# A change to a kernel

A Trainium2 kernel in raw Bass. Each change is traced through the code before it is run; then its result is given, and at the end why.

## The inputs

The reference program's inputs, by name, type and shape:

~~~text
L0_attn_x: float32 [2, 1024, 128]
L0_attn_Wq: float32 [128, 128]
L0_attn_Wk: float32 [128, 128]
L0_attn_Wv: float32 [128, 128]
L0_attn_Wo: float32 [128, 128]
L0_attn_Wd: float32 [1, 128]
L0_attn_bd: float32 [1]
L0_attn_out_scale: float32 [1]
L0_ffn_routers: float32 [4, 128, 16]
L0_ffn_W1: float32 [16, 128, 512]
L0_ffn_W2: float32 [16, 512, 128]
L1_attn_W_ctrl: float32 [128, 864]
L1_attn_b_ctrl: float32 [864]
L1_attn_W_block: float32 [64, 2, 2]
L1_attn_qconv_w: float32 [128, 4]
L1_attn_kconv_w: float32 [128, 4]
L1_attn_vconv_w: float32 [128, 4]
L1_attn_rms_m_w: float32 [8]
L1_attn_rms_v_w: float32 [128]
L1_attn_W_out: float32 [256, 128]
L1_attn_b_out: float32 [128]
L1_ffn_router_w: float32 [8, 128]
L1_ffn_router_b: float32 [8]
L1_ffn_expert_w: float32 [8, 128, 128]
L1_ffn_expert_b: float32 [8, 128]
~~~

## The kernel

This version passes the check below. Parts that the changes do not touch are left out, as marked.

~~~python
import math
import concourse.bass as bass
from concourse import mybir
from contextlib import ExitStack
F32 = mybir.dt.float32
BF16 = mybir.dt.bfloat16
I32 = mybir.dt.int32
ALU = mybir.AluOpType
ACT = mybir.ActivationFunctionType
AX_X = mybir.AxisListType.X
def build(nc, ins, out):
    x_in = ins["L0_attn_x"]
    B, S, D = x_in.shape
    P = 128
    N = B * S
    NT = N // P
    TB = S // P
    routers, W1, W2 = ins["L0_ffn_routers"], ins["L0_ffn_W1"], ins["L0_ffn_W2"]
    L, _, E = routers.shape
    FF = W1.shape[2]
# ... lines 21 to 23 left out
    G = 4
    NG = NT // G
# ... lines 26 to 28 left out
    E1 = ins["L1_ffn_expert_w"].shape[0]
    HD = ins["L1_attn_rms_m_w"].shape[0]
    H = D // HD
# ... lines 32 to 34 left out
    OFF = [sum(sizes[:n]) for n in range(len(sizes) + 1)]
    C = N // P
    NC = S // C
    CG = 8
# ... lines 39 to 46 stand in the diff
    y_dram = nc.dram_tensor("results", [N + NS * P, D], F32, kind="Internal")
    with ExitStack() as ctx:
        def sb(name, shape, dt=F32):
            return ctx.enter_context(nc.sbuf_tensor(name, shape, dt))
        def sem(name):
            return ctx.enter_context(nc.semaphore(name))
        PS = ctx.enter_context(nc.psum_tensor("PS", [P, 8, 512], F32))
        W1s = sb("W1s", [P, E * FF])
        W2s = sb("W2s", [P, E * FC * D])
        xres = sb("xres", [P, NT, D])
        xrow = sb("xrow", [P, NT, XW])
        xcur = xrow[:, :, 0:D]
        xT = sb("xT", [P, N])
# ... lines 60 to 62 left out
        kT = sb("kT", [P, N])
# ... lines 64 to 67 left out
        ident = sb("ident", [P, P])
# ... lines 69 to 72 left out
        after = sb("after", [P, P])
# ... lines 74 to 117 left out
        ewT = sb("ewT", [P, E1 * D])
# ... lines 119 to 123 left out
        plane_tmp = sb("plane_tmp", [P, S])
# ... lines 125 to 129 left out
        wblk = sb("wblk", [P, 4])
        nwblk = sb("nwblk", [P, 4])
# ... lines 132 to 140 left out
        perm = sb("perm", [P, P])
        seqmean = sb("seqmean", [P, B])
        eps_col = sb("eps_col", [P, 1])
        eps_kq = sb("eps_kq", [P, 1])
# ... lines 145 to 147 left out
        nstd = selbuf[:, :].rearrange("p (n m) -> p n m", n=2)
# ... lines 149 to 153 left out
        y0 = sb("y0", [P, VC + 1, 2])
        lg1 = tcmpbuf[:, :].rearrange("p (n t e) -> p n t e", n=4, e=E1)
        sel = selbuf[:, :].rearrange("p (t e) -> p t e", t=NT)
        rev1 = rev[:, E - E1:E]
        U = 2 * S
        u = [W1s[:, n * U:(n + 1) * U] for n in range(4)] + [W2s[:, n * U:(n + 1) * U] for n in range(4)]
        pre = W1s[:, 0:3 * B * (K - 1 + S)].rearrange("p (n b t) -> p n b t", n=3, b=B)
        post = [u[4], u[5], u[6]]
        sqb = u[7]
# ... lines 163 to 168 stand in the diff
        Qc = kT[:, :].rearrange("p (t h i) -> p t h i", t=C, h=H)
        Vc = vtok[:, :, :].rearrange("p t (h i) -> p t h i", h=H)
        bKc = wdec[:, :, :].rearrange("p b (t h i) -> p (b t) h i", h=H, i=HD)
        xcur_f = xrow[:, :, :].rearrange("p t d -> p (t d)")[:, 0:N]
        X = [v.rearrange("p (c h i) -> p c h i", h=H, i=HD) for v in (xcur_f, u[0])]
        tmp = u[1].rearrange("p (c h i) -> p c h i", h=H, i=HD)
        aX = u[2].rearrange("p (c h i) -> p c h i", h=H, i=HD)
        qX = [v.rearrange("p (c h i) -> p c h i", h=H, i=HD) for v in (u[3], u[7])]
        qeffT = u[4].rearrange("p (t c) -> p t c", t=C)
        olocT = swt[:, :, :].rearrange("p b (t c) -> p (b t) c", c=P)
        PT = qT[:, 0:S].rearrange("p (i c) -> p i c", i=HD)
        QT0 = kT[:, S:U]
        QT = qT[:, S:U].rearrange("p (j c) -> p j c", j=HD)
        Sall = kT[:, 0:S].rearrange("p (c j) -> p c j", j=HD)
        BD = W1s[:, 0:2 * U].rearrange("p (n b c m) -> p n b c m", n=2, b=B, c=CG)
        BDS = W1s[:, 2 * U:4 * U].rearrange("p (n b c m) -> p n b c m", n=2, b=B, c=CG)
        gate = u[5].rearrange("p (t d) -> p t d", d=D)
        vproj = u[6].rearrange("p (t d) -> p t d", d=D)
        vT = zneg
        vsq = slotbuf[:, 0:U].rearrange("p (r t) -> p r t", r=2)
        vstd, vinv = mx[:, :].rearrange("p (b t) -> p b t", b=B), first
        scaled = u[6].rearrange("p (n e o) -> p n e o", n=2, e=E1)
# ... lines 191 to 255 left out
        pa_mm = sem("pa_mm")
        pa_ev = sem("pa_ev")
        pd_mm = sem("pd_mm")
# ... lines 259 to 261 left out
        conv_done = sem("conv_done")
        post_ready = sem("post_ready")
        ang_red = sem("ang_red")
# ... lines 265 to 271 stand in the diff
        sel_ready = sem("sel_ready")
        x_new = sem("x_new")
        ax_ready = sem("ax_ready")
        r_ready = sem("r_ready")
        rT_mm = sem("rT_mm")
        rT_ev = sem("rT_ev")
        trans_mm = sem("trans_mm")
        trans_ev = sem("trans_ev")
# ... lines 280 to 285 left out
        y1_mm = sem("y1_mm")
        y1_ev = sem("y1_ev")
        ysum_mm = sem("ysum_mm")
        ysum_ev = sem("ysum_ev")
        o_ready = sem("o_ready")
        planes_ready = sem("planes_ready")
        vec_done = sem("vec_done")
        y0_ready = sem("y0_ready")
        v_ready = [sem(f"v_ready{r}") for r in range(2)]
# ... lines 295 to 301 left out
        gate_ev = sem("gate_ev")
        eb_mm = sem("eb_mm")
        eb_ev = sem("eb_ev")
# ... lines 305 to 318 left out
        TWO_PI = 2 * math.pi
        TWO_PI_HI = 6.28125
        TWO_PI_LO = TWO_PI - TWO_PI_HI
        PI_DOWN = 3.1415925
        ROUND = 1.5 * 2 ** 23
# ... lines 324 to 330 left out
        def _(sp):
            for g in range(NG):
                sp.dma_start(xres[:, g * G:(g + 1) * G, :], x_tiles[:, g * G:(g + 1) * G, :]).then_inc(ld_x[g], 16)
# ... lines 334 to 342 left out
            sp.dma_start(W1s[:, :].rearrange("d (e f) -> d e f", e=E), W1.rearrange("e d f -> d e f")).then_inc(ld_w1, 16)
# ... lines 344 to 347 left out
            def load(dst, src):
                sp.dma_start(dst, src).then_inc(ld_l1, 16)
# ... lines 350 to 354 left out
            for n, w in enumerate("kqv"):
                load(taps[:, n, :], ins[f"L1_attn_{w}conv_w"][:, :])
                part = OFF[{"q": 3, "k": 4, "v": 5}[w]]
# ... lines 358 to 372 left out
            for l in range(L):
                def load_tile(i, c):
# ... lines 375 to 379 left out
                    src = xs_tiles[l][:, bass.ds(k, 1), :].rearrange("p t d -> p (t d)") if not isinstance(k, int) \
                        else xs_tiles[l][:, k, :]
                    sp.dma_start(xring[:, r, :], src).then_inc(ld_tile[r], 16)
# ... lines 383 to 390 left out
                for g in range(NG):
                    tt = slice(g * G, (g + 1) * G)
                    sp.dma_start(xcur[:, tt, :], y_tiles[:, tt, :]).then_inc(ld_tok[g], 16)
            sp.wait_ge(pads, 1)
            for t in range(G):
                sp.dma_start(ebias[32 * t:32 * t + E1, t, :], ins["L1_ffn_expert_b"][:, :]).then_inc(ld_ebias, 16)
            out_tiles = out.rearrange("b (t p) d -> p (b t) d", p=P)
            for n, g in enumerate(ORDER):
                sp.wait_ge(x3_ready, n + 1)
                sp.dma_start(out_tiles[:, g * G:(g + 1) * G, :], xres[:, g * G:(g + 1) * G, :]).then_inc(st_out, 16)
            sp.wait_ge(st_out, 16 * NG)
        @block.gpsimd
        def _(pool):
            seq = [0]
            def step(ins_):
                seq[0] += 1
                ins_.then_inc(pool_seq, 1)
                pool.wait_ge(pool_seq, seq[0])
# ... lines 409 to 482 left out
            M4 = mpl.rearrange("p r i (c t) -> p r i c t", t=VL)
            Z3 = zneg.rearrange("p r (c t) -> p r c t", t=VL)
            def vec_step(t):
                for r in range(2):
                    seq[0] += 1
                    pool.tensor_tensor(vprod[:, r, :, :, :], M4[:, r, :, :, t].unsqueeze(2).to_broadcast([P, 2, 2, VC]),
                                       M4[:, :, :, :, t - 1], ALU.mult).then_inc(pool_seq, 1)
                step(pool.tensor_tensor(yprod[:, :, :, :], M4[:, :, :, :, t],
                                        Z3[:, :, :, t - 1].unsqueeze(1).to_broadcast([P, 2, 2, VC]), ALU.mult))
                seq[0] += 1
                pool.tensor_tensor(M4[:, :, :, :, t], vprod[:, :, 0, :, :], vprod[:, :, 1, :, :],
                                   ALU.add).then_inc(pool_seq, 1)
                step(pool.tensor_tensor(ysum[:, :, :], yprod[:, :, 0, :], yprod[:, :, 1, :], ALU.add))
                o = pool.tensor_tensor(Z3[:, :, :, t], ysum[:, :, :], Z3[:, :, :, t], ALU.subtract)
                if t < VL - 1:
# ... lines 498 to 525 stand in the diff
                pool.wait_ge(x_new, t + 1)
                if t >= 2:
                    pool.wait_ge(rT_mm, t - 1)
                pool.tensor_tensor(qX[t % 2], X[(t + 1) % 2], Qc[:, t, :, :].unsqueeze(1).to_broadcast([P, 2 * HD, H, HD]),
                                   ALU.mult).then_inc(r_ready, 1)
                if t == 0:
                    step(pool.tensor_scalar(swt[:, :, :], swt[:, :, :], 1.0, None, ALU.subtract))
                elif t == 1:
                    pool.tensor_tensor(zneg, zneg, swt[:, :, :], ALU.mult).then_inc(planes_ready, 1)
                    pool.wait_ge(planes_ready, 1)
                    step(pool.tensor_scalar(Z3[:, :, :, 0], Z3[:, :, :, 0], -1.0, None, ALU.mult))
# ... lines 537 to 548 stand in the diff
                    pool.wait_ge(corr_mm, B * CG * (g - 1))
                for b in range(B):
                    pool.wait_ge(s_ready[b], CG * (g + 1) - 1)
                    c0 = b * NC + g * CG
                    pool.tensor_tensor(BDS[:, g % 2, b, :, :].rearrange("p c (j h) -> p (c j) h", h=H),
# ... lines 554 to 569 stand in the diff
            def step(ins_):
                seq[0] += 1
                ins_.then_inc(dve_seq, 1)
                dve.wait_ge(dve_seq, seq[0])
            def norm_mean(n, g):
                tt = slice(g * G, (g + 1) * G)
# ... lines 576 to 583 left out
                dve.tensor_tensor(xcur[:, tt, :], xres[:, tt, :], stat[:, 0, tt].unsqueeze(2).to_broadcast([P, G, D]),
                                  ALU.subtract).then_inc(centred, 1)
            def norm_var(n, g):
                tt = slice(g * G, (g + 1) * G)
# ... lines 588 to 590 left out
                dve.tensor_scalar(stat[:, 1, tt], stat[:, 1, tt], 1.0 / D, 1e-5, ALU.mult, ALU.add).then_inc(ln_var, 1)
            def norm_scale(n, g):
                tt = slice(g * G, (g + 1) * G)
# ... lines 594 to 609 left out
            def route(l):
# ... lines 611 to 613 left out
                if l == 0:
                    dve.tensor_scalar(ldec[:, 0, :], lg[:, :, E], bd[:, 0:1], None, ALU.add).then_inc(dec_eps, 1)
                step(dve.tensor_reduce(mx[:, :], lg[:, :, 0:E], AX_X, ALU.max))
                dve.tensor_tensor(sh[:, :, :], lg[:, :, 0:E], mx[:, :].unsqueeze(2).to_broadcast([P, NT, E]),
                                  ALU.subtract).then_inc(shifted, 1)
# ... lines 619 to 647 left out
            def attention(b):
# ... lines 649 to 666 left out
                for g in range(TB // G):
                    dve.wait_ge(proj_mm, b * (TB // G) + g + 1)
                    tt = slice(b * TB + g * G, b * TB + (g + 1) * G)
                    dve.scalar_tensor_tensor(out=xres[:, tt, :], in0=PS[:, 6 + g, :].rearrange("p (t d) -> p t d", t=G),
                                             scalar=oscale[:, 0:1], in1=xres[:, tt, :],
                                             op0=ALU.mult, op1=ALU.add).then_inc(attn_added, 1)
            def prepare():
                dve.wait_ge(ld_l1, LD_L1)
                dve.wait_ge(consts1, 1)
                for n in range(2):
                    dve.wait_ge(pd_mm, n + 1)
                    dve.tensor_copy(ewT[:, n * 512:(n + 1) * 512], PS[:, 6 + n, :]).then_inc(pd_ev, 1)
                dve.tensor_copy(wmrow16[:, :, :], wmrow[:, :].unsqueeze(2).to_broadcast([1, HD, H])).then_inc(diag_ready, 1)
# ... lines 680 to 682 left out
                dve.wait_ge(pd_mm, 3)
# ... lines 684 to 686 left out
            def tile_dve(l, i, c):
                k = i * R + c
                at = l * NS
                if c < NS:
# ... lines 691 to 693 left out
                    dve.tensor_copy(w1st[:, c % 2, :], W1s[:, bass.ds(w, FF)]).then_inc(w1_staged, 1)
# ... lines 695 to 706 left out
            for l in range(L):
# ... lines 708 to 711 left out
                if l == 0:
                    dve.wait_ge(dec_sig, 1)
                    dve.tensor_scalar(ldec[:, 1, :], ldec[:, 1, :], 1e-8, None, ALU.add).then_inc(dec_eps, 1)
# ... lines 715 to 728 left out
            job = [3]
            def bank():
                dve.wait_ge(pd_mm, job[0] + 1)
                job[0] += 1
                return PS[:, 6 + (job[0] - 1) % 2, :]
            def conv(n):
                dve.wait_ge(pa_ev, CTRL_EV[n])
                dve.wait_ge(pads, 1)
                o = post[n].rearrange("p (b t) -> p b t", b=B)
                step(dve.tensor_scalar(o, pre[:, n, :, 0:S], taps[:, n, 0:1], None, ALU.mult))
                for j in range(1, K):
                    c = dve.scalar_tensor_tensor(out=o, in0=pre[:, n, :, j:j + S], scalar=taps[:, n, j:j + 1], in1=o,
                                                 op0=ALU.mult, op1=ALU.add)
                    if j < K - 1:
                        step(c)
# ... lines 744 to 764 stand in the diff
            dve.wait_ge(pd_ev, job[0])
            step(dve.tensor_reduce(mx[:, :], lg1[:, 0, :, :], AX_X, ALU.max))
            dve.tensor_tensor(lg1[:, 1, :, :], lg1[:, 0, :, :], mx[:, :].unsqueeze(2).to_broadcast([P, NT, E1]),
                              ALU.subtract).then_inc(sh1, 1)
            dve.wait_ge(sh1, 1)
            step(dve.scalar_tensor_tensor(out=lg1[:, 3, :, :], in0=lg1[:, 1, :, :], scalar=0.0,
                                          in1=rev1.unsqueeze(1).to_broadcast([P, NT, E1]),
# ... lines 772 to 784 left out
            dve.wait_ge(pa_ev, PA_ALL)
            def expert_sum(g):
                tt = slice(g * G, (g + 1) * G)
                dve.wait_ge(ysum_mm, (g + 1) * G)
                dve.tensor_tensor(xres[:, tt, :], xres[:, tt, :], PS[:, 6 + g % 2, :].rearrange("p (t d) -> p t d", t=G),
                                  ALU.add).then_inc(ysum_ev, 1)
            for t in range(C):
# ... lines 792 to 796 left out
                step(dve.tensor_tensor(tmp, pred[:, :, :].unsqueeze(3).to_broadcast([P, 2 * HD, H, HD]),
                                       bKc[:, t, :, :].unsqueeze(1).to_broadcast([P, 2 * HD, H, HD]), ALU.mult))
                if t >= G + 2 and t % G == 2:
                    expert_sum(t // G - 1)
                dve.wait_ge(ax_ready, t + 1)
                if t >= 2:
                    dve.wait_ge(r_ready, t - 1)
                dve.tensor_tensor(xn, aX, tmp, ALU.subtract).then_inc(x_new, 1)
# ... lines 805 to 816 stand in the diff
                                  PT[:, :, b * NC:b * NC + CG].rearrange("p i c -> p c i").unsqueeze(3).to_broadcast([P, CG, HD, H]),
                                  headof[:, :].unsqueeze(1).unsqueeze(1).to_broadcast([P, CG, HD, H]),
# ... lines 819 to 827 stand in the diff
                                             in1=y0[:, c + 1, :], op0=ALU.mult, op1=ALU.add)
                if c < VC - 1:
                    step(o)
                else:
                    o.then_inc(y0_ready, 1)
                    dve.wait_ge(y0_ready, 1)
            def vec_final(n):
                t4 = sinp.rearrange("p (c t) -> p c t", t=VL)
                if n % 2 == 0:
                    step(dve.tensor_tensor(t4, M4[:, 1, n // 2, :, :],
                                           y0[:, 0:VC, n // 2].unsqueeze(2).to_broadcast([P, VC, VL]), ALU.mult))
                elif n == 1:
                    step(dve.tensor_tensor(Z3[:, 1, :, :], Z3[:, 1, :, :], t4, ALU.add))
                else:
                    dve.tensor_tensor(Z3[:, 1, :, :], Z3[:, 1, :, :], t4, ALU.add).then_inc(v_ready[1], 1)
            dve.wait_ge(trans_ev, 6)
# ... lines 844 to 846 left out
            for c in range(1, NC - 1):
                for b in range(B):
# ... lines 849 to 858 stand in the diff
            g = NC // CG - 1
            dve.wait_ge(corr_mm, B * CG * (g - 1))
            for b in range(B):
                dve.wait_ge(s_ready[b], NC - 1)
                c0 = b * NC + g * CG
                dve.tensor_tensor(BDS[:, g % 2, b, :, :].rearrange("p c (j h) -> p (c j) h", h=H),
                                  Sall[:, c0:c0 + CG, :].rearrange("p c j -> p (c j)").unsqueeze(2).to_broadcast([P, CG * HD, H]),
                                  headof[:, :].unsqueeze(1).to_broadcast([P, CG * HD, H]),
                                  ALU.mult).then_inc(bds_last, 1)
            def reads(n):
                half = ORDER[n]
                dve.wait_ge(corr_mm, B * (NC // 2 if half % 2 == 0 else NC))
                src = PS[:, half, :].rearrange("p (c t) -> p c t", t=C)
                cc = slice(half * (P // NG), (half + 1) * (P // NG))
                dve.tensor_tensor(oT[:, half * 512:(half + 1) * 512].rearrange("p (c t) -> p c t", t=C), src,
                                  olocT[:, :, cc].rearrange("p t c -> p c t"), ALU.add).then_inc(o_ready, 1)
# ... lines 875 to 886 left out
            def result(n):
                half = ORDER[n]
                tt = slice(half * G, (half + 1) * G)
                dve.wait_ge(out_mm, n + 1)
                dve.wait_ge(vp_ev, NG)
                dve.wait_ge(gate_ev, NG)
# ... lines 893 to 895 left out
                dve.tensor_tensor(xres[:, tt, :], xres[:, tt, :], xcur[:, tt, :], ALU.add).then_inc(x3_ready, 1)
# ... lines 897 to 913 left out
        def _(act):
            def layernorm(n):
                for g in range(NG + 1):
# ... lines 917 to 920 left out
                    if g:
                        tt = slice((g - 1) * G, g * G)
                        act.wait_ge(ln_var, n * NG + g)
                        act.activation(stat[:, 2, tt], stat[:, 1, tt], ACT.Sqrt).then_inc(ln_std, 1)
            layernorm(0)
            def tokens_T(l):
                for g in range(NG):
                    act.wait_ge(xt_tr, l * NG + g + 1)
                    act.activation(xT[:, g * 512:(g + 1) * 512], PS[:, g % 2, :], ACT.Copy).then_inc(xt_ready, 1)
            def qkv():
                for n in range(3 * NG):
# ... lines 932 to 938 left out
                    act.activation(dst, bank, ACT.Copy).then_inc(qkv_ready, 1)
            def attention(b):
                for j in reversed(range(TB)):
# ... lines 942 to 945 left out
                    act.activation(wdec[:, n % 2, 0:w], dist[:, S - w:S], ACT.Exp,
                                   scale=ldec[:, 2, b * TB + j:b * TB + j + 1]).then_inc(decay_w, 1)
                act.wait_ge(ret_mm, (b + 1) * TB)
                for h in range(S // 512):
                    if b:
                        act.wait_ge(proj_mm, b * (TB // G))
                    act.activation(retT[:, h * 512:(h + 1) * 512], PS[:, 4 + h, :], ACT.Copy).then_inc(ret_ev, 1)
            def tile_act(l, i, c):
# ... lines 954 to 960 left out
                if c >= 2:
# ... lines 962 to 966 left out
                    act.activation(yring[:, r, :], PS[:, 4 + c % 2, 0:D], ACT.Copy,
                                   scale=slot_w[:, r:r + 1]).then_inc(y_ev, 1)
            for l in range(L):
# ... lines 970 to 972 left out
                if l == 0:
                    act.wait_ge(dec_eps, 1)
                    act.activation(ldec[:, 1, :], ldec[:, 0, :], ACT.Sigmoid).then_inc(dec_sig, 1)
# ... lines 976 to 990 left out
            job = [0]
            def evac(dst, func, **more):
                act.wait_ge(pa_mm, job[0] + 1)
                act.activation(dst, PS[:, 2 + job[0] % 4, :], func, **more).then_inc(pa_ev, 1)
                job[0] += 1
            def plane(n, dst, func):
                for h in range(S // 512):
                    evac(dst[:, h * 512:(h + 1) * 512], func, bias=pbias[:, n:n + 1])
            def ctrl(n):
                for b in range(B):
                    for h in range(S // 512):
                        a = K - 1 + h * 512
                        evac(pre[:, n, b, a:a + 512], ACT.Identity, bias=cbias[:, n:n + 1])
            def silu(n):
                act.wait_ge(conv_done, n + 1)
                act.activation(post[n], post[n], ACT.Silu).then_inc(post_ready, 1)
                act.wait_ge(post_ready, n + 1)
            def square(n):
# ... lines 1009 to 1051 stand in the diff
            act.wait_ge(sh1, 1)
            act.activation(lg1[:, 2, :, :], lg1[:, 1, :, :], ACT.Exp).then_inc(ex1, 1)
            act.wait_ge(ab_ready, 1)
            evac(selT, ACT.Copy)
            act.wait_ge(conv_done, 3)
            def reads_evac(g):
# ... lines 1058 to 1060 left out
                tt = slice(g * G, (g + 1) * G)
                act.activation(qeffT[:, tt, :].rearrange("p t c -> p (t c)"), PS[:, g % 2, :], ACT.Copy).then_inc(rT_ev, 1)
                act.activation(olocT[:, tt, :].rearrange("p t c -> p (t c)"), PS[:, 2 + g % 2, :], ACT.Copy).then_inc(rT_ev, 1)
            act.wait_ge(ab_ready, 1)
            act.wait_ge(xstate0, 1)
            def expert_scale(t):
                if t >= 2:
                    act.wait_ge(ysum_mm, t - 1)
                act.wait_ge(y1_mm, t + 1)
                act.wait_ge(sel_ready, 1)
                for e in range(E1):
                    o = act.activation(scaled[:, t % 2, e, :], PS[:, 4 + e // 4, e % 4 * D:(e % 4 + 1) * D], ACT.Copy,
                                       scale=sel[:, t, e:e + 1])
                o.then_inc(y1_ev, 1)
            for t in range(C):
                if t:
                    act.wait_ge(x_new, t)
                for h in range(H):
                    o = act.activation(aX[:, :, h, :], X[t % 2][:, :, h, :],
                                       ACT.Copy, scale=ab[:, t, h:h + 1])
                o.then_inc(ax_ready, 1)
                if t % G == 1 and t > G:
                    reads_evac(t // G - 1)
                if 2 <= t < 2 + NG:
                    g = t - 2
# ... lines 1086 to 1094 stand in the diff
            for n in range(2):
                trans_evac(n, PT[:, 4 * n:4 * n + 4, :].rearrange("p i c -> p (i c)"))
            for n in range(2):
                trans_evac(2 + n, QT0[:, n * 512:(n + 1) * 512])
# ... lines 1099 to 1101 left out
            act.wait_ge(trans_ev, 6)
# ... lines 1103 to 1111 left out
            for g in range(1, NC // CG):
# ... lines 1113 to 1119 left out
                if g == 4:
                    for r in range(2):
                        act.wait_ge(v_ready[r], 1)
                        act.wait_ge(v_ready[1 - r], 1)
                        act.activation(vsq[:, r, :], vT[:, r, :], ACT.Square).then_inc(vsq_ready, 1)
                if g == 5:
                    act.wait_ge(vms_mm, 1)
                    act.activation(vstd[:, :], PS[:, 1, 0:NT].rearrange("p (t b) -> p b t", b=B), ACT.Sqrt,
                                   bias=eps_col[:, 0:1]).then_inc(vstd_ready, 1)
# ... lines 1129 to 1136 left out
            def roots(n):
                half = ORDER[n]
                act.wait_ge(oms_mm, n + 1)
                act.activation(ostd[:, half * G * H:(half + 1) * G * H], PS[:, 4 + n % 2, 0:G * H], ACT.Sqrt,
                               bias=eps_col[:, 0:1]).then_inc(ostd_ready, 1)
            def spread(n):
                half = ORDER[n]
                act.wait_ge(oinv_ready, n + 1)
                act.activation(oinvx[:, half * 512:(half + 1) * 512].rearrange("p (t j h) -> p t j h", j=HD, h=H),
                               oinv[:, half * G * H:(half + 1) * G * H].rearrange("p (t h) -> p t h", h=H)
                               .unsqueeze(2).to_broadcast([P, G, HD, H]), ACT.Copy).then_inc(oinvx_ready, 1)
# ... lines 1148 to 1160 left out
        def _(pe):
# ... lines 1162 to 1205 left out
            def attention(b):
# ... lines 1207 to 1235 left out
                for g in range(TB // G):
                    pe.wait_ge(ret_ev, b * (S // 512) + g + 1)
# ... lines 1238 to 1241 left out
            def prepare():
                pe.wait_ge(ld_l1, LD_L1)
                pe.wait_ge(pos_ready, B + 1)
                for n in range(2):
                    for e in range(4):
                        m = pe.transpose(PS[:, 6 + n, e * D:(e + 1) * D], ew_raw[:, n * 4 + e, :], ident[:, :])
                    m.then_inc(pd_mm, 1)
                pe.wait_ge(diag_ready, 1)
                pe.wait_ge(pd_ev, 1)
                pe.matmul(PS[:, 6, 0:1], wmrow16[0:1, :, :].rearrange("p i h -> p (i h)"), ident[0:1, 0:1],
                          start=True, stop=True).then_inc(pd_mm, 1)
                pe.wait_ge(pd_ev, 3)
            def tile_mm(l, i, c):
                k = i * R + c
                at = l * NS
                if c < NS:
                    pe.wait_ge(ld_tile[c % R], passed(l, i, c) * 16)
                    pe.transpose(PS[:, c % 2, 0:P], xring[:, c % R, 0:D], ident[:, :]).then_inc(x_tr, 1)
# ... lines 1260 to 1306 left out
            def abank():
                n = aj[0]
                aj[0] += 1
                if n >= 4:
                    pe.wait_ge(pa_ev, n - 3)
                return PS[:, 2 + n % 4, :]
            def dbank():
# ... lines 1314 to 1317 left out
            def plane(first_col, stride):
                for h in range(S // 512):
                    o = abank()
                    for b in range(B):
                        m = pe.matmul(o[b * 64:(b + 1) * 64, :], wc[:, first_col:first_col + 63 * stride + 1:stride],
                                      xT[:, b * S + h * 512:b * S + (h + 1) * 512], start=True, stop=True)
                    m.then_inc(pa_mm, 1)
            def ctrl(part):
                for g in range(NG):
                    pe.matmul(abank(), wc[:, OFF[part]:OFF[part + 1]], xT[:, g * 512:(g + 1) * 512],
                              start=True, stop=True).then_inc(pa_mm, 1)
            def by_step(v, t):
                return v.rearrange("p (c t) -> p t c", t=C)[:, t, :]
            def sumsq(n):
                o = abank()
                pe.wait_ge(sq_ready, n + 1)
                for t in range(C):
                    m = pe.matmul(o[:, t * H:(t + 1) * H], by_step(sqb, t), headsel[:, :], start=True, stop=True)
                m.then_inc(pa_mm, 1)
            def chunks(v, bank, done):
                for g in range(NG):
                    o = bank()
# ... lines 1340 to 1348 stand in the diff
            for t in range(C):
# ... lines 1350 to 1360 stand in the diff
                m = pe.matmul(o[:, t * E1:(t + 1) * E1], xT[:, t * P:(t + 1) * P], rw1[:, :], start=True, stop=True)
            m.then_inc(pd_mm, 1)
            pe.wait_ge(post_ready, 3)
            chunks(post[2], abank, pa_mm)
            o = abank()
            pe.wait_ge(sel_ready, 1)
            for g in range(NG):
                m = pe.transpose(o[:, g * P:(g + 1) * P], sel[:, g * G:(g + 1) * G, :].rearrange("p t e -> p (t e)"),
                                 ident[:, :])
# ... lines 1370 to 1375 stand in the diff
                if n == 0 and g >= 2:
                    pe.wait_ge(ysum_ev, g - 1)
                if n == 0 and g == 1:
                    pe.wait_ge(gate_ev, NG)
# ... lines 1380 to 1397 stand in the diff
                    for n in range(G):
                        tt = t * G + n
                        pe.matmul(PS[:, 7, n * D:(n + 1) * D], xT[:, tt * P:(tt + 1) * P], wc[:, OFF[8]:OFF[9]],
                                  start=True, stop=False)
# ... lines 1402 to 1407 stand in the diff
                        m = pe.matmul(PS[:, 2 * n + g % 2, (t % G) * P:(t % G + 1) * P],
# ... lines 1409 to 1427 stand in the diff
                    pe.wait_ge(rT_ev, 2 * (NG - 1))
                if g >= 2:
                    pe.wait_ge(eb_ev, g - 1)
                pe.matmul(PS[:, 2 * (g % 2), :], selT[:, g * P:(g + 1) * P], ebias.rearrange("p t o -> p (t o)"),
                          start=True, stop=True).then_inc(eb_mm, 1)
            def correct(b, c):
                g = c // CG
                if c == 0 and b == 0:
                    pe.wait_ge(rT_ev, 2 * NG)
                    pe.wait_ge(eb_ev, NG)
# ... lines 1438 to 1454 left out
            def vec_proj(n):
# ... lines 1456 to 1460 left out
                half = slice(b * 64, (b + 1) * 64)
                for t in range(G):
                    tb = ORDER[n] % 2 * G + t
                    for r in range(2):
# ... lines 1465 to 1478 stand in the diff
                    pe.wait_ge(bd_first, B)
                elif c % CG == 0:
                    pe.wait_ge(bd_ready, c // CG)
                for b in range(B):
                    pe.wait_ge(s_ready[b], c)
                    pe.matmul(PS[:, 4 + b, 0:HD], BD[:, (c // CG) % 2, b, c % CG, :], Sall[:, b * NC + c, :],
# ... lines 1485 to 1490 stand in the diff
                    vec_proj(c - VINV)
                if VINV + 5 <= c < VINV + 7:
                    vec_proj(c - VINV - 3)
# ... lines 1494 to 1498 left out
            def mean_squares(n):
# ... lines 1500 to 1503 left out
                for t in range(G):
                    tt = half * G + t
# ... lines 1506 to 1508 left out
            def turn(n):
# ... lines 1510 to 1513 left out
                for t in range(G):
                    tt = half * G + t
                    m = pe.transpose(PS[:, 6 + n % 2, t * P:(t + 1) * P], oinvx[:, tt * P:(tt + 1) * P], ident[:, :])
                m.then_inc(oinv_tr, 1)
            def project(n):
                half = ORDER[n]
                pe.wait_ge(m_ready, n + 1)
                for t in range(G):
                    tt = half * G + t
# ... lines 1523 to 1563 left out
~~~

## The check

Each version is built for the chip and then run in the instruction-level simulator with its race detector on. The run must end, and the outputs must be finite and agree with the reference within bounds. A version can fail by a data race, a semaphore race, a deadlock, NaN or inf, wrong values, a read of memory that it has not written, or a refusal by the build. The simulator fills memory that was never written with NaN and refuses most reads of bytes that still belong to an earlier tile. The race detector takes semaphore waits and drains, with what follows from them, as order. Queue order serves between TensorE's matmuls and transposes, except in the row-tile case below; on another engine it does not order a compute instruction's write after an earlier compute instruction's read, whatever the distance. It also counts as data races, when nothing orders them, two engines on one PSUM bank and 32-partition quadrant, reads included; two matmuls from different row tiles of one tiling mode into one bank and quadrant; and two Pool instructions in which different Q7 cores both read or both write the same 16 partitions, the cores being counted from each operand's start partition. A wait on an engine's compute instruction covers its earlier compute instructions. Most reads of SBUF or PSUM bytes last written under another tensor's name are refused, padding included.

## Change 1, to the kernel above

~~~diff
--- before.py
+++ after.py
@@ -39,8 +39,10 @@
     VL = 32
     VC = S // VL
     ORDER = (0, 2, 1, 3)
+    BIAS_AT = range(2, 2 + 2 * NG, 2)
+    VSTART = 6
     VSUM, VINV = 29, 35
-    CTRL_EV, LEN_EV = (4, 10, 19), (15, 24)
+    CTRL_EV, LEN_EV = (6, 10, 14), (19, 24)
     assert B * NC == P and B * (D // 2) == P and OFF[-1] == NCTRL
     assert D == P and (NS - PRE) % R == 0 and PRE > R
     xs_dram = [nc.dram_tensor(f"sorted_x{l}", [NS * P, XW], F32, kind="Internal") for l in range(L)]
@@ -163,6 +165,7 @@
         u0p, u1p = swt[:, 0, :], swt[:, 1, :]
         angp, kp, cosp = retT[:, :], dist[:, :], cosb[:, :]
         sinp = kp
+        cos_part = (plane_tmp[:, :], angp, W1s[:, 7 * S:8 * S], cosp)
         mpl = slotbuf[:, :].rearrange("p (r i t) -> p r i t", r=2, i=2)
         zneg = hbuf[:, :].rearrange("p (r t) -> p r t", r=2)
         Kc = qT[:, :].rearrange("p (t h i) -> p t h i", t=C, h=H)
@@ -265,7 +268,7 @@
         sincos = sem("sincos")
         cos_ready = sem("cos_ready")
         prod_ready = sem("prod_ready")
-        prod_used = sem("prod_used")
+        len_ready = sem("len_ready")
         bk_ready = sem("bk_ready")
         sh1 = sem("sh1")
         ex1 = sem("ex1")
@@ -498,28 +501,19 @@
                     step(o)
                 else:
                     o.then_inc(vec_done, 1)
-            low = mpl[:, 0, 0, :]
-            pool.wait_ge(pa_ev, 6)
-            step(pool.tensor_scalar(kp, angp, 1.0 / TWO_PI, ROUND, ALU.mult, ALU.add))
-            step(pool.tensor_scalar(kp, kp, ROUND, None, ALU.subtract))
-            for part in (TWO_PI_HI, TWO_PI_LO):
-                step(pool.tensor_scalar(low, kp, -part, None, ALU.mult))
-                step(pool.tensor_tensor(angp, angp, low, ALU.add))
-            pool.tensor_scalar(angp, angp, PI_DOWN, -PI_DOWN, ALU.min, ALU.max).then_inc(ang_red, 1)
             pool.wait_ge(sincos, 2)
             step(pool.tensor_tensor(cosp, cosp, cosp, ALU.mult))
             pool.tensor_scalar(cosp, cosp, -2.0, 1.0, ALU.mult, ALU.add).then_inc(cos_ready, 1)
+            for n in range(4):
+                r, i = n % 2, n // 2
+                pool.wait_ge(prod_ready, 2 * (n + 1))
+                pool.wait_ge(pa_ev, LEN_EV[0] - 1)
+                step(pool.tensor_tensor(mpl[:, r, i, :], mpl[:, r, i, :], cos_part[n], ALU.add))
+                step(pool.tensor_tensor(mpl[:, r, i, :], mpl[:, r, i, :], (u0p, u1p)[r], ALU.mult))
             pool.wait_ge(pd_ev, 4 + NG)
             pool.wait_ge(ab_ready, 1)
             pool.tensor_tensor(bKc, Kc, ab[:, :, H:2 * H].unsqueeze(3).to_broadcast([P, C, H, HD]),
                                ALU.mult).then_inc(bk_ready, 1)
-            for n in range(4):
-                r, i = n % 2, n // 2
-                pool.wait_ge(prod_ready, 2 * (n + 1))
-                pool.tensor_tensor(mpl[:, r, i, :], mpl[:, r, i, :], (plane_tmp[:, :], angp)[n % 2],
-                                   ALU.add).then_inc(prod_used, 1)
-                pool.wait_ge(prod_used, n + 1)
-                step(pool.tensor_tensor(mpl[:, r, i, :], mpl[:, r, i, :], (u0p, u1p)[r], ALU.mult))
             pool.wait_ge(pa_ev, LEN_EV[1] - 1)
             pool.wait_ge(pd_ev, 4 + 2 * NG)
             for t in range(C):
@@ -537,12 +531,12 @@
                 else:
                     for v in range(2 * t - 3, 2 * t - 1):
                         vec_step(v)
-            for v in range(2 * C - 3, VL):
-                vec_step(v)
             pool.wait_ge(r_ready, C)
             step(pool.memset(Sall[:, 0:1, :], 0.0))
             pool.memset(Sall[:, NC:NC + 1, :], 0.0).then_inc(s0_ready, 1)
             pool.wait_ge(s0_ready, 1)
+            for v in range(2 * C - 3, VL):
+                vec_step(v)
             t4 = angp.rearrange("p (c t) -> p c t", t=VL)
             for g in range(NC // CG - 1):
                 if g >= 2:
@@ -554,16 +548,15 @@
                                        Sall[:, c0:c0 + CG, :].rearrange("p c j -> p (c j)").unsqueeze(2).to_broadcast([P, CG * HD, H]),
                                        headof[:, :].unsqueeze(1).to_broadcast([P, CG * HD, H]),
                                        ALU.mult).then_inc(bds_ready, 1)
-                if g == 1 or g == 2:
-                    i = g - 1
+                if g == 1:
                     pool.wait_ge(y0_ready, 1)
-                    step(pool.tensor_tensor(t4, M4[:, 0, i, :, :],
-                                            y0[:, 0:VC, i].unsqueeze(2).to_broadcast([P, VC, VL]), ALU.mult))
-                    o = pool.tensor_tensor(Z3[:, 0, :, :], Z3[:, 0, :, :], t4, ALU.add)
-                    if i == 0:
-                        step(o)
-                    else:
-                        o.then_inc(v_ready[0], 1)
+                    for i in range(2):
+                        step(pool.tensor_tensor(t4, M4[:, 0, i, :, :],
+                                                y0[:, 0:VC, i].unsqueeze(2).to_broadcast([P, VC, VL]), ALU.mult))
+                        o = pool.tensor_tensor(Z3[:, 0, :, :], Z3[:, 0, :, :], t4, ALU.add)
+                        if i == 0:
+                            step(o)
+                    o.then_inc(v_ready[0], 1)
         @block.vector
         def _(dve):
             seq = [0]
@@ -744,21 +737,34 @@
                 c.then_inc(conv_done, 1)
                 dve.wait_ge(conv_done, n + 1)
             def unit(n, dst):
-                dve.wait_ge(pa_ev, LEN_EV[n])
-                step(dve.reciprocal(nstd[:, n, :], nstd[:, n, :]))
                 for g in range(NG):
                     inv = nstd[:, n, g * G * H:(g + 1) * G * H]
                     dve.tensor_tensor(dst[:, g * G:(g + 1) * G, :, :].rearrange("p t h i -> p (t h) i"),
                                       bank().rearrange("p (m i) -> p m i", i=HD),
                                       inv.unsqueeze(2).to_broadcast([P, G * H, HD]), ALU.mult).then_inc(pd_ev, 1)
                 dve.wait_ge(pd_ev, job[0])
+            dve.wait_ge(pa_ev, 2)
+            step(dve.tensor_scalar(kp, angp, 1.0 / TWO_PI, ROUND, ALU.mult, ALU.add))
+            step(dve.tensor_scalar(kp, kp, ROUND, None, ALU.subtract))
+            step(dve.scalar_tensor_tensor(out=angp, in0=kp, scalar=-TWO_PI_HI, in1=angp, op0=ALU.mult, op1=ALU.add))
+            step(dve.scalar_tensor_tensor(out=angp, in0=kp, scalar=-TWO_PI_LO, in1=angp, op0=ALU.mult, op1=ALU.add))
+            dve.tensor_scalar(angp, angp, PI_DOWN, -PI_DOWN, ALU.min, ALU.max).then_inc(ang_red, 1)
             conv(0)
-            conv(1)
             dve.tensor_tensor(abraw[:, :, :], bank().rearrange("p (t h) -> p t h", t=C),
                               abbias[:, :].unsqueeze(1).to_broadcast([P, C, 2 * H]), ALU.add).then_inc(pd_ev, 1)
             dve.wait_ge(pd_ev, job[0])
+            conv(1)
+            dve.wait_ge(cos_ready, 1)
+            for n in range(4):
+                r, i = n % 2, n // 2
+                a, w = wblk[:, 2 * i:2 * i + 1], wblk[:, 2 * i + 1:2 * i + 2]
+                dve.tensor_scalar(mpl[:, r, i, :], sinp, a if r else nwblk[:, 2 * i + 1:2 * i + 2], None,
+                                  ALU.mult).then_inc(prod_ready, 1)
+                dve.tensor_scalar(cos_part[n], cosp, w if r else a, None, ALU.mult).then_inc(prod_ready, 1)
+            conv(2)
+            dve.wait_ge(len_ready, 1)
+            step(dve.reciprocal(nstd, nstd))
             unit(0, Kc)
-            conv(2)
             unit(1, Qc)
             dve.tensor_tensor(lg1[:, 0, :, :], bank()[:, 0:NT * E1].rearrange("p (t e) -> p t e", t=NT),
                               rb1[:, :].unsqueeze(1).to_broadcast([P, NT, E1]), ALU.add).then_inc(pd_ev, 1)
@@ -805,12 +811,6 @@
                 dve.wait_ge(x_new, t + 1)
             expert_sum(NG - 1)
             dve.wait_ge(ysum_ev, NG)
-            for g in range(NG):
-                tt = slice(g * G, (g + 1) * G)
-                dve.wait_ge(eb_mm, g + 1)
-                dve.tensor_tensor(xres[:, tt, :], xres[:, tt, :], PS[:, 2 * (g % 2), :].rearrange("p (t d) -> p t d", t=G),
-                                  ALU.add).then_inc(eb_ev, 1)
-            dve.wait_ge(eb_ev, NG)
             dve.wait_ge(trans_ev, 2)
             for b in range(B):
                 dve.tensor_tensor(BD[:, 0, b, :, :].rearrange("p c (i h) -> p c i h", h=H),
@@ -819,9 +819,16 @@
                                   ALU.mult).then_inc(bd_first, 1)
             M4 = mpl.rearrange("p r i (c t) -> p r i c t", t=VL)
             Z3 = zneg.rearrange("p r (c t) -> p r c t", t=VL)
-            dve.wait_ge(vec_done, 1)
             step(dve.memset(y0[:, 0, :], 0.0))
+            def expert_bias(g):
+                tt = slice(g * G, (g + 1) * G)
+                dve.wait_ge(eb_mm, g + 1)
+                dve.tensor_tensor(xres[:, tt, :], xres[:, tt, :], PS[:, 2 * (g % 2), :].rearrange("p (t d) -> p t d", t=G),
+                                  ALU.add).then_inc(eb_ev, 1)
+                dve.wait_ge(eb_ev, g + 1)
             def vec_start(c):
+                if c == 0:
+                    dve.wait_ge(vec_done, 1)
                 step(dve.scalar_tensor_tensor(out=y0[:, c + 1, :], in0=M4[:, :, 0, c, VL - 1], scalar=y0[:, c, 0:1],
                                               in1=Z3[:, :, c, VL - 1], op0=ALU.mult, op1=ALU.add))
                 o = dve.scalar_tensor_tensor(out=y0[:, c + 1, :], in0=M4[:, :, 1, c, VL - 1], scalar=y0[:, c, 1:2],
@@ -849,10 +856,12 @@
                     dve.wait_ge(scan_mm[b], c)
                     dve.tensor_tensor(Sall[:, b * NC + c + 1, :], PS[:, 4 + b, 0:HD], QT[:, :, b * NC + c],
                                       ALU.add).then_inc(s_ready[b], 1)
-                    if 2 * (c - 1) + b < VC:
-                        vec_start(2 * (c - 1) + b)
-                if VC // 2 < c <= VC // 2 + 4:
-                    vec_final(c - VC // 2 - 1)
+                    if 0 <= 2 * (c - VSTART) + b < VC:
+                        vec_start(2 * (c - VSTART) + b)
+                if c - 1 in BIAS_AT:
+                    expert_bias(BIAS_AT.index(c - 1))
+                if 0 <= c - VSTART - VC // 2 < 4:
+                    vec_final(c - VSTART - VC // 2)
                 if c == VINV:
                     dve.wait_ge(vstd_ready, 1)
                     dve.reciprocal(vinv[:, :], mx[:, :]).then_inc(vinv_ready, 1)
@@ -1009,43 +1018,31 @@
                 if n:
                     act.wait_ge(pa_mm, LEN_EV[0])
                 act.activation(sqb, post[n], ACT.Square).then_inc(sq_ready, 1)
-            def length(n):
-                act.wait_ge(pa_mm, LEN_EV[n])
-                act.activation(nstd[:, n, :], PS[:, 2 + job[0] % 4, 0:C * H], ACT.Sqrt, bias=eps_kq[:, 0:1]).then_inc(pa_ev, 1)
+            def length2(n):
+                act.wait_ge(pa_mm, job[0] + 1)
+                act.activation(nstd[:, n, :], PS[:, 2 + job[0] % 4, 0:C * H], ACT.Copy).then_inc(pa_ev, 1)
                 job[0] += 1
-            def products(n):
-                r, i = n % 2, n // 2
-                a, w = 2 * i, 2 * i + 1
-                if n >= 2:
-                    act.wait_ge(prod_used, n - 1)
-                act.activation(mpl[:, r, i, :], sinp, ACT.Copy,
-                               scale=(wblk[:, a:a + 1] if r else nwblk[:, w:w + 1])).then_inc(prod_ready, 1)
-                act.activation((plane_tmp[:, :], angp)[n % 2], cosp, ACT.Copy,
-                               scale=(wblk[:, w:w + 1] if r else wblk[:, a:a + 1])).then_inc(prod_ready, 1)
+            plane(4, angp, ACT.Identity)
             ctrl(0)
-            plane(4, angp, ACT.Identity)
             ctrl(1)
-            plane(0, u0p, ACT.Sigmoid)
-            plane(1, u1p, ACT.Sigmoid)
-            silu(0)
-            square(0)
-            length(0)
+            ctrl(2)
             act.wait_ge(ang_red, 1)
             act.activation(cosp, angp, ACT.Sin, scale=0.5).then_inc(sincos, 1)
             act.activation(sinp, angp, ACT.Sin).then_inc(sincos, 1)
+            plane(0, u0p, ACT.Sigmoid)
+            plane(1, u1p, ACT.Sigmoid)
             act.wait_ge(pd_ev, 4)
             act.activation(ab[:, :, :], abraw[:, :, :], ACT.Sigmoid).then_inc(ab_ready, 1)
-            ctrl(2)
+            silu(0)
+            square(0)
+            length2(0)
             silu(1)
             square(1)
-            act.wait_ge(cos_ready, 1)
-            products(0)
-            products(1)
             plane(2, zneg[:, 0, :], ACT.Silu)
             plane(3, zneg[:, 1, :], ACT.Silu)
-            length(1)
-            products(2)
-            products(3)
+            length2(1)
+            act.wait_ge(pa_ev, job[0])
+            act.activation(nstd, nstd, ACT.Sqrt, bias=eps_kq[:, 0:1]).then_inc(len_ready, 1)
             silu(2)
             for g in range(NG):
                 evac(Vc[:, g * G:(g + 1) * G, :, :].rearrange("p t h i -> p (t h i)"), ACT.Copy)
@@ -1086,9 +1083,7 @@
                     act.wait_ge(gate_mm, g + 1)
                     act.activation(gate[:, g * G:(g + 1) * G, :].rearrange("p t d -> p (t d)"), PS[:, 7, :],
                                    ACT.Sigmoid).then_inc(gate_ev, 1)
-                if t:
-                    expert_scale(t - 1)
-            expert_scale(C - 1)
+                expert_scale(t)
             def trans_evac(n, dst):
                 act.wait_ge(trans_mm, n + 1)
                 act.activation(dst, PS[:, (4, 5, 6, 7, 6, 7)[n], :], ACT.Copy).then_inc(trans_ev, 1)
@@ -1340,9 +1335,10 @@
                     for t in range(G):
                         m = pe.transpose(o[:, t * P:(t + 1) * P], by_step(v, g * G + t), ident[:, :])
                     m.then_inc(done, 1)
+            plane(OFF[1], 1)
             ctrl(4)
-            plane(OFF[1], 1)
             ctrl(3)
+            ctrl(5)
             plane(OFF[0], 2)
             plane(OFF[0] + 1, 2)
             o = dbank()
@@ -1350,11 +1346,10 @@
                 m = pe.matmul(o[:, t * 2 * H:(t + 1) * 2 * H], by_step(xT[:, :], t), wc[:, OFF[6]:OFF[8]], start=True, stop=True)
             m.then_inc(pd_mm, 1)
             sumsq(0)
-            chunks(post[0], dbank, pd_mm)
-            ctrl(5)
             plane(OFF[2], 2)
             plane(OFF[2] + 1, 2)
             sumsq(1)
+            chunks(post[0], dbank, pd_mm)
             chunks(post[1], dbank, pd_mm)
             o = dbank()
             for t in range(NT):
@@ -1370,6 +1365,13 @@
             m.then_inc(pa_mm, 1)
             pe.wait_ge(pa_ev, PA_ALL)
             pe.wait_ge(pd_ev, dj[0])
+            def experts(t):
+                if t:
+                    pe.wait_ge(y1_ev, t)
+                for n in range(E1 * D // 512):
+                    m = pe.matmul(PS[:, 4 + n, :], xT[:, t * P:(t + 1) * P], ewT[:, n * 512:(n + 1) * 512],
+                                  start=True, stop=True)
+                m.then_inc(y1_mm, 1)
             def expert_sum(t):
                 pe.wait_ge(y1_ev, t + 1)
                 g, n = t // G, t % G
@@ -1380,18 +1382,33 @@
                 for e in range(E1):
                     m = pe.matmul(PS[:, 6 + g % 2, n * D:(n + 1) * D], ident[:, :], scaled[:, t % 2, e, :], start=(e == 0), stop=(e == E1 - 1))
                 m.then_inc(ysum_mm, 1)
+            def transitions():
+                pe.wait_ge(x_new, C)
+                for n in range(4):
+                    if n == 2:
+                        pe.wait_ge(ysum_ev, NG - 1)
+                    elif n == 3:
+                        pe.wait_ge(ysum_ev, NG)
+                    for i in range(4):
+                        x = X[C % 2]
+                        if n < 2:
+                            src = x.rearrange("p c h i -> p (c h) i")[:, 0:P, n * 4 + i]
+                        else:
+                            src = x[:, HD + (n - 2) * 4 + i, :, :].rearrange("p h i -> p (h i)")
+                        m = pe.transpose(PS[:, 4 + n, i * P:(i + 1) * P], src, ident[:, :])
+                    m.then_inc(trans_mm, 1)
+                for n in range(2):
+                    pe.wait_ge(trans_ev, 3 + n)
+                    pe.matmul(PS[:, 6 + n, :], perm[:, :], QT0[:, n * 512:(n + 1) * 512],
+                              start=True, stop=True).then_inc(trans_mm, 1)
+            experts(0)
             for t in range(C):
                 g = t // G
                 if t % G == 0 and g >= 2:
                     pe.wait_ge(rT_ev, 2 * (g - 1))
-                if t:
-                    pe.wait_ge(y1_ev, t)
-                for n in range(E1 * D // 512):
-                    m = pe.matmul(PS[:, 4 + n, :], xT[:, t * P:(t + 1) * P], ewT[:, n * 512:(n + 1) * 512],
-                                  start=True, stop=True)
-                m.then_inc(y1_mm, 1)
-                if t:
-                    expert_sum(t - 1)
+                if t < C - 1:
+                    experts(t + 1)
+                expert_sum(t)
                 if t < NG:
                     if t:
                         pe.wait_ge(gate_ev, t)
@@ -1402,6 +1419,8 @@
                         m = pe.matmul(PS[:, 7, n * D:(n + 1) * D], ones_row[0:1, :], ogbias[0:1, :],
                                       start=False, stop=True)
                     m.then_inc(gate_mm, 1)
+                if t == C - 1:
+                    transitions()
                 pe.wait_ge(r_ready, t + 1)
                 for n in range(2):
                     for i in range(HD):
@@ -1409,19 +1428,6 @@
                                       qX[t % 2].rearrange("p c h i -> p (c h) i")[:, n * P:(n + 1) * P, i], ident[:, :],
                                       start=(i == 0), stop=(i == HD - 1))
                 m.then_inc(rT_mm, 1)
-            pe.wait_ge(x_new, C)
-            pe.wait_ge(gate_ev, NG)
-            expert_sum(C - 1)
-            pe.wait_ge(ysum_ev, NG)
-            for n in range(4):
-                for i in range(4):
-                    x = X[C % 2]
-                    if n < 2:
-                        src = x.rearrange("p c h i -> p (c h) i")[:, 0:P, n * 4 + i]
-                    else:
-                        src = x[:, HD + (n - 2) * 4 + i, :, :].rearrange("p h i -> p (h i)")
-                    m = pe.transpose(PS[:, 4 + n, i * P:(i + 1) * P], src, ident[:, :])
-                m.then_inc(trans_mm, 1)
             def expert_bias(g):
                 if g == 0:
                     pe.wait_ge(ld_ebias, 16 * G)
@@ -1465,14 +1471,6 @@
                         m = pe.matmul(PS[:, 1 + 2 * b, t * D:(t + 1) * D], vT[half, r, tb * P:(tb + 1) * P], wo_v[half, r, :],
                                       start=(r == 0), stop=(r == 1))
                 m.then_inc(vp_mm, 1)
-            expert_bias(0)
-            expert_bias(1)
-            for n in range(2):
-                pe.wait_ge(trans_ev, 3 + n)
-                pe.matmul(PS[:, 6 + n, :], perm[:, :], QT0[:, n * 512:(n + 1) * 512],
-                          start=True, stop=True).then_inc(trans_mm, 1)
-            expert_bias(2)
-            expert_bias(3)
             pe.wait_ge(trans_ev, 6)
             for c in range(1, NC - 1):
                 if c == 1:
@@ -1485,6 +1483,8 @@
                               start=True, stop=True).then_inc(scan_mm[b], 1)
                     if c >= 2 * CG:
                         correct(b, c - 2 * CG)
+                if c in BIAS_AT:
+                    expert_bias(BIAS_AT.index(c))
                 if c == VSUM:
                     vec_squares()
                 if VINV <= c < VINV + 2:
~~~

### Trace

1. Hunks, in order.
- Constants: `BIAS_AT` = 2, 4, 6, 8 (NG = 4); `VSTART = 6`; `CTRL_EV = (6, 10, 14)`, `LEN_EV = (19, 24)`.
- `cos_part`: plane_tmp, angp, `W1s[:, 7S:8S]`, cosp.
- Semaphore `prod_used` replaced by `len_ready`.
- Pool: angle reduction removed; the mpl add and multiply loop moves ahead of bKc, with a wait on `pa_ev >= 18`.
- Pool: the trailing `vec_step` calls move after the Sall memsets; both t4/Z3 updates run at g == 1.
- DVE: angle reduction and products added; one reciprocal on all of nstd; order becomes conv0, abraw, conv1, products, conv2, unit0, unit1.
- DVE: `expert_bias` moves into the scan loop; `vec_done` wait moves into `vec_start(0)`; vec_start and vec_final shift by VSTART.
- ACT: new evacuation order, `length2` copies, a single Sqrt, and `expert_scale(t)` in trip t.
- PE: abank order changed, `chunks(post[0])` later, `experts` one trip ahead, `transitions()` inside t = C−1, `expert_bias` in the scan.

2. Sizes. PT uses 4·128 = 512 per bank with HD = 8, and `PT = qT[:, 0:S]` gives S = 1024. B·64 = 128 gives B = 2, so N = 2048, C = 16, NC = 64, VC = 32, U = 2048.

3. abank job counts on PE: plane4 1–2, ctrl(4) 3–6, ctrl(3) 7–10, ctrl(5) 11–14, u0 15–16, u1 17–18, sumsq(0) 19, planes 20–23, sumsq(1) 24. ACT evacuates in the same order. CTRL_EV (6, 10, 14), LEN_EV (19, 24) and Pool's `LEN_EV[0] - 1` = 18 and `LEN_EV[1] - 1` = 23 all agree. The dbank order is abraw (4), unit0 (5–8), unit1 (9–12), lg1, the same on PE and DVE.

4. Deadlock in this phase? ACT waits for `ang_red` after ctrl(2); DVE needs only `pa_ev >= 2` for it. conv(1) needs pa_ev 10. `cos_ready` follows the two Sin activations. conv(2) needs 14. `len_ready` needs jobs up to 24, and PE issues those before the dbank chunks that wait on DVE. Pool's loop needs `prod_ready` and pa_ev 18. No cycle forms. `chunks(post[0])` follows `sq_ready >= 1`, which ACT raises after `post_ready >= 1`.

5. New DVE writes of kp and angp. `dve.wait_ge(pa_ev, 2)` covers ACT's two evacuations into angp. The steps are chained. The Sin activations read angp after `ang_red`. The write `cos_part[1] = angp` comes after `cos_ready`, which follows `sincos >= 2`, so the reads of angp by Sin are ordered before it. ACT's write of sinp = kp follows `ang_red`, which covers DVE's reads of kp.

6. `cos_part[2] = W1s[:, 7168:8192]`. `pre` spans 3·2·(K−1+1024) = 6144 + 6(K−1) elements, below 7168 for any small K. The range is the upper half of u[3] = qX[0], which Pool writes later, after its own `step`-closed reads of cos_part. No overlap in time.

7. The products loop on DVE. It contains no `step` and no wait between its eight instructions:
- n=0: mpl[0,0] from sinp; `cos_part[0]` = plane_tmp from cosp (read of cosp, inc prod_ready to 2).
- n=1: mpl[1,0]; angp from cosp (read, 4).
- n=2: mpl[0,1]; W1s part from cosp (read, 6).
- n=3: mpl[1,1]; `dve.tensor_scalar(cos_part[3], cosp, ...)` with `cos_part[3] = cosp`, which writes cosp in place.
Is the write of cosp at n=3 ordered after the reads of cosp at n = 0, 1, 2? The only wait is `dve.wait_ge(cos_ready, 1)` ahead of the loop. DVE never waits on `prod_ready` or `dve_seq` inside it. The check states that on an engine other than TensorE, queue order does not order a write after an earlier read, whatever the distance. The eighth instruction therefore writes bytes of `cosb` that instructions 2, 4 and 6 read, with nothing between them. This is a write-after-read race on SBUF, and it occurs on every schedule. The old ACT version wrote its products of cosp only to plane_tmp and angp and guarded their reuse with `prod_used`; it never wrote cosp. All these lines are printed, so no hidden wait can close it.

8. Pool consumer of the products. Trip n waits `prod_ready >= 2(n+1)`, raised by DVE alone in order, and pa_ev 18 for u0p/u1p. Adds and multiplies are stepped. These are ordered. Values: mpl = ±sin·w + cos·a times u, the same as before.

9. nstd. ACT's `length2` copies, then `act.wait_ge(pa_ev, job[0])` at 24, then Sqrt in place, then `len_ready`; DVE's reciprocal is stepped before unit(0). That chain is complete. The `square(1)` overwrite of sqb waits `pa_mm >= 19`, which is sumsq(0).

10. Expert loop. `experts(t+1)` waits `y1_ev >= t+1` before rewriting banks 4–5, and `expert_scale(t)` waits `y1_mm >= t+1` and `ysum_mm >= t−1`. ACT's `reads_evac` for group g−1 in trip t = 4g+1 needs rT_mm from trips up to 4g−1, already issued. Gate at t = 2: ACT waits gate_mm 1, issued in PE trip 0. `expert_sum` at t = 4 waits `gate_ev >= 4`, which ACT raises in its trip 5, after `expert_scale(4)`; that needs experts(4), issued in PE trip 3. ACT trip 5 first runs `reads_evac(0)`, whose waits are in lines left out; trips 0–3 of rT precede PE trip 4. No cycle shows.

11. `transitions()` at t = 15. Banks 4–5 follow `y1_ev >= 16` from `expert_sum(15)`; bank 6 waits `ysum_ev >= 3`, bank 7 `ysum_ev >= 4`. It waits `trans_ev >= 3, 4` ahead of the last rT matmuls. ACT's trans_evac comes after its loop, and needs no rT_mm of 16 in the printed lines. QT0 = kT[S:U] overlaps Qc, read by Pool at t = 15 (`r_ready` 16), and PE no longer waits `r_ready >= 16` before the transposes. ACT's write of QT0 in trans_evac(2) follows only `trans_mm >= 3`, which does not include r_ready 16. Qc[15] lies at kT[1920:2048], inside QT0's second half. That is a possible second race, later than step 7.

12. `expert_bias` at c = 2, 4, 6, 8 uses banks 0 and 2; `correct` starts at c = 16 and waits `eb_ev >= 4`. DVE runs its part at c = 3, 5, 7, 9. vec_start spans c = 6–21 and vec_final c = 22–25, before VSUM = 29. Pool at g == 1 waits `y0_ready` (DVE c = 21), which needs no BDS for g = 2 until c = 32. No cycle.

13. Ranking. The in-place write of cosp in step 7 comes early, is certain on every schedule, and no printed wait closes it. The QT0/Qc overlap of step 11 would come later and is of the same kind. No deadlock or build refusal was found ahead of these. The forecast is a data race on `cosb` within DVE's products loop.

Verdict before the run: it fails with a data race (chance of passing: 6 in 100).

### Result

The version failed with a data race.

~~~text
RaceCondition: Single-core race (core 0)
WRITE(kT) without proper synchronization with prior op READ(kT) which is Pool instruction #424, but this WRITE is only synchronized with Pool instructions through #411.
Prior Instruction I-1535 :  PL TensorTensor wait:S[rT_mm]>=14 out=[dt.float32@W2s_set+6144:[[8192, 128], [1, 2048]]] in=[dt.float32@xrow_set:[[2080, 128], [1, 2048]], dt.float32@kT_set+1920:[[2048, 128], [0, 16], [1, 128]]] op=AluOpType.mult  update:S[r_ready]++1
Current Instruction I-5296 : ACT Activation wait:S[trans_mm]>=4 out=[dt.float32@kT_set+1536:[[2048, 128], [1, 512]]] in=[dt.float32@PS_set+3584:[[4096, 128], [1, 512]], 0, 1, 0] func=ActivationFunctionType.Copy  update:S[trans_ev]++1
~~~

## Trying a fix

Step 11 found this: Pool #424 reads kT+1920, Qc[15], while ACT writes 512 columns at kT+1536, ordered only through Pool #411. trans_evac needs r_ready 16. Step 7's unordered cosp overwrite was not the fault reported, yet is the same slip; a prod_ready wait mends it.

~~~diff
--- before.py
+++ after.py
@@ -759,4 +759,6 @@
                 r, i = n % 2, n // 2
                 a, w = wblk[:, 2 * i:2 * i + 1], wblk[:, 2 * i + 1:2 * i + 2]
+                if n == 3:
+                    dve.wait_ge(prod_ready, 6)
                 dve.tensor_scalar(mpl[:, r, i, :], sinp, a if r else nwblk[:, 2 * i + 1:2 * i + 2], None,
                                   ALU.mult).then_inc(prod_ready, 1)
@@ -1090,4 +1092,5 @@
             for n in range(2):
                 trans_evac(n, PT[:, 4 * n:4 * n + 4, :].rearrange("p i c -> p (i c)"))
+            act.wait_ge(r_ready, C)
             for n in range(2):
                 trans_evac(2 + n, QT0[:, n * 512:(n + 1) * 512])
~~~

Both QT0 copies now follow all 16 Pool reads of Qc. Pool's last product needs x_new 16 and rT_mm 14, both available before transitions, so the wait closes no cycle. DVE raises prod_ready to 6 before n=3, so that wait is satisfiable and its later increments follow it. The remaining risk is another fault later in the scan, where several lines are left out. Chance of passing: 80 in 100.

The patched version passed the check.

The run confirms that no race report, deadlock or wrong value remains; the patched version was not run on a chip. The `r_ready` wait cures the fault. It gives up overlap of Pool's last product with both `QT0` copies, though `trans_evac(2)` did not need it; waiting before `trans_evac(3)` alone would suffice. The `prod_ready` wait was not tested alone, so nothing proves that the check needs it.

## Why change 1 failed

The deciding rule is in the Trainium skill, "Trainium Architecture — The Big Picture": engines run in parallel and synchronize only through semaphores. Before the change the transposes stood after the loop, behind `pe.wait_ge(r_ready, t + 1)` at 16, and `trans_mm` carried that order to ACT. The result on a chip could be wrong: if Pool lags, it multiplies by transposed data instead of `Qc[:, 15]` (not run).

The trace in hindsight. The outcome, a data race, was forecast by a wrong cause. Step 13 ranked step 7's `cosp` write first, "certain on every schedule". The failing run had passed that write, since Pool's trips need `prod_ready` 8 long before the reported read, and no report came. Under the check's stated rule the write lacks order; why it drew no report is not shown. The patched version orders it, so its pass tells nothing about the unguarded form.

Step 11 held the reported fault but called it "a possible second race" and named the wrong writer: "trans_evac(2) follows only `trans_mm >= 3`". That call writes kT[1024:1536], `Qc` steps 8 to 11, already covered by `r_ready >= 15`. The racing write is `trans_evac(3)`.

Step 8's formula for `mpl` holds for r = 0 only; for r = 1 the code gives sin·a + cos·w, times u. Both are as they were before the change.

Step 10 rested on the left-out waits of `reads_evac`, step 12 on the left-out body of `correct`; the patched version's pass shows that neither closes a cycle.

To carry over. When a block is hoisted above a semaphore wait on its engine, list every buffer that it and its downstream evacuations write, find the other views of the same bytes, and check that every reader that the crossed wait covered is still ordered before each of those writes. A wait ahead of the new position can do this, and so can one ahead of the write on the engine that makes it, as in the patch.
